# A change to a kernel

A Trainium2 kernel in raw Bass. Each change is traced through the code before it is run; then its result is given, and at the end why.

## The inputs

From the reference program:

~~~python
kernel_name = 'mk_adaln_d2_jaxref_r8_2a34aa'
~~~

The reference program's inputs, by name, type and shape:

~~~text
L0_attn_x: float32 [4, 512, 128]
L0_attn_W_qkv: float32 [128, 384]
L0_attn_W_out: float32 [128, 128]
L0_ffn_w_router: float32 [128, 8]
L0_ffn_w1: float32 [8, 128, 512]
L0_ffn_b1: float32 [8, 512]
L0_ffn_w2: float32 [8, 512, 128]
L0_ffn_b2: float32 [8, 128]
L0_c: float32 [4, 128]
L0_wmod: float32 [128, 768]
L1_attn_Wqkv: float32 [128, 384]
L1_attn_Wproj: float32 [128, 128]
L1_attn_lambda_q1: float32 [64]
L1_attn_lambda_k1: float32 [64]
L1_attn_lambda_q2: float32 [64]
L1_attn_lambda_k2: float32 [64]
L1_ffn_gate_w: float32 [8, 128]
L1_ffn_w1: float32 [8, 448, 128]
L1_ffn_w2: float32 [8, 128, 448]
L1_ffn_w3: float32 [8, 448, 128]
L1_c: float32 [4, 128]
L1_wmod: float32 [128, 768]
~~~

## The kernel

This version passes the check below. Parts that the changes do not touch are left out, as marked.

~~~python
import math
from contextlib import ExitStack
import numpy as np
import concourse.bass as bass
from concourse import mybir
F32 = mybir.dt.float32
BF16 = mybir.dt.bfloat16
I32 = mybir.dt.int32
ALU = mybir.AluOpType
ACT = mybir.ActivationFunctionType
AX = mybir.AxisListType
P = 128
B, T, D = 4, 512, 128
NI = T // P
NT = B * NI
H0, HD = 16, 8
E = 8
F0, F1 = 512, 448
EPS = 1e-5
SHIFT_A, SCALE_A, GATE_A, SHIFT_B, SCALE_B, GATE_B = range(6)
class Chain:
    def __init__(self, eng, sem, base=0):
        self.eng, self.sem, self.base, self.n = eng, sem, base, 0
    def step(self, ins):
        self.n += 1
        ins.then_inc(self.sem, 1)
    def wait(self):
        self.eng.wait_ge(self.sem, self.base + self.n)
    def link(self, ins):
        self.step(ins)
        self.wait()
# ... lines 32 to 40 stand in the diff
    ang = np.arange(T, dtype=np.float32)[:, None] * inv[None, :]
    ang = np.concatenate([ang, ang], axis=1)
    sign = np.array([-1.0] * (HD // 2) + [1.0] * (HD // 2), np.float32)
    cos, sin = np.cos(ang).astype(np.float32), (np.sin(ang) * sign).astype(np.float32)
    tok = np.stack([cos.reshape(P, NI, HD), sin.reshape(P, NI, HD)], axis=1)
    scale = np.float32(HD ** -0.5)
    feat = [np.tile((t * scale).reshape(P, NI, HD).transpose(2, 1, 0).reshape(HD, T), (H0, 1)) for t in (cos, sin)]
    return tok.astype(np.float32), np.stack(feat, axis=1).astype(np.float32)
def phase_setup_and_attention0(nc, dram, sb, ps, sem):
    x_sb, mod = sb["x"], sb["mod"]
    PS = ps
    with ExitStack() as ctx:
        def buf(name, shape, dt=F32):
            return ctx.enter_context(nc.sbuf_tensor(name, shape, dt))
        def semaphore(name):
            return taken(nc, sb, name)
# ... lines 57 to 90 left out
        x_in = [semaphore(f"x_in{b}") for b in range(B)]
        mod_in, mod1_in, attn_in, const_in = (semaphore(n) for n in ("mod_in", "mod1_in", "attn_in", "const_in"))
        squares_in, small_in = semaphore("squares_in"), semaphore("small_in")
        dve, pool = semaphore("dve_a"), semaphore("pool_a")
        silu_done, silu_spread, mod_mm, mod_raw, mod_ready = (semaphore(n) for n in (
            "silu_done", "silu_spread", "mod_mm", "mod_raw", "mod_ready"))
        var_ready, rstd_ready, h_ready, ht_mm, ht_ready = (semaphore(n) for n in (
            "var_ready", "rstd_ready", "h_ready", "ht_mm", "ht_ready"))
        q_mm, q_prod, q_rot, q_min, q_exp, qf_ready = (semaphore(n) for n in (
            "q_mm", "q_prod", "q_rot", "q_min", "q_exp", "qf_ready"))
        k_mm, k_prod, k_rot, k_min, k_exp, kf_ready, v_ready = (semaphore(n) for n in (
            "k_mm", "k_prod", "k_rot", "k_min", "k_exp", "kf_ready", "v_ready"))
        kv_mm, bd_ready, nd_mm, o_ready, ot_mm, ot_ready, out_mm, x_ready, ones_ready = (semaphore(n) for n in (
            "kv_mm", "bd_ready", "nd_mm", "o_ready", "ot_mm", "ot_ready", "out_mm", "x_ready", "ones_ready"))
        block = ctx.enter_context(nc.Block())
        @block.sync
        def _(sp):
            sp.dma_start(c_t[:], dram["c_t"]).then_inc(mod_in, 16)
            sp.dma_start(wmod[:, 0, :], dram["wmod"][:, 0, :]).then_inc(mod_in, 16)
            for b in range(B):
                sp.dma_start(x_sb[:, b * NI:(b + 1) * NI, :],
                             dram["x"][b].rearrange("(p i) d -> p i d", i=NI)).then_inc(x_in[b], 16)
            sp.dma_start(wmod[:, 1, :], dram["wmod"][:, 1, :]).then_inc(mod1_in, 16)
            sp.dma_start(sb["ident"][:], dram["ident"]).then_inc(const_in, 16)
            sp.dma_start(wq[:], dram["wq"]).then_inc(attn_in, 16)
            sp.dma_start(wkv[:], dram["wkv"]).then_inc(attn_in, 16)
            sp.dma_start(rope_f[:], dram["rope_f"]).then_inc(attn_in, 16)
            sp.dma_start(rope_t[:], dram["rope_t"]).then_inc(attn_in, 16)
            sp.dma_start(bdmask[:], dram["bdmask"]).then_inc(attn_in, 16)
            sp.dma_start(wo[:], dram["wo0"]).then_inc(attn_in, 16)
            sp.dma_start(squares_f[:], dram["squares"]).then_inc(squares_in, 16)
            for name in ("falling", "table", "router", "homes", "spare"):
                sp.dma_start(sb[name][:], dram[name]).then_inc(small_in, 16)
            sp.wait_ge(small_in, 5 * 16)
        @block.gpsimd
        def _(gp):
            nc.gpsimd.memset(v_one[:, :, :, D:], 1.0).then_inc(ones_ready, 1)
            nc.gpsimd.memset(sb["minus_half"][:], -0.5).then_inc(pool, 1)
            gp.wait_ge(pool, 1)
            for b in range(B):
                gp.wait_ge(var_ready, b + 1)
                nc.gpsimd.tensor_tensor(rstd[:, b * NI:(b + 1) * NI], veps[:, b * NI:(b + 1) * NI],
                                        sb["minus_half"][:, 0:NI], ALU.pow).then_inc(rstd_ready, 1)
            for b in range(B):
                gp.wait_ge(q_prod, 2 * b + 2)
                nc.gpsimd.tensor_tensor(qr[:, b, :], qc[:, b, :], qs[:, b, :], ALU.add).then_inc(q_rot, 1)
                gp.wait_ge(k_prod, 2 * b + 2)
                nc.gpsimd.tensor_tensor(kr[:, b], kc[:, b], ks[:, b], ALU.add).then_inc(k_rot, 1)
        @block.vector
        def _(ve):
# ... lines 141 to 162 left out
            for b in range(B):
# ... lines 164 to 170 left out
                nc.vector.tensor_scalar(veps[:, b * NI:(b + 1) * NI], mv[:, b * NI:(b + 1) * NI, 1], EPS, None,
                                        ALU.add).then_inc(var_ready, 1)
# ... lines 173 to 185 left out
            for b in range(B):
# ... lines 187 to 190 left out
                for n, dst in enumerate((kc, ks)):
                    nc.vector.tensor_tensor(
                        dst[:, b].rearrange("p i (h d) -> p i h d", d=HD),
                        PS[:, 2:2 + NI, n * D:(n + 1) * D].rearrange("p i (h d) -> p i h d", d=HD),
                        rope_t[:, n].unsqueeze(2).to_broadcast([P, NI, H0, HD]), ALU.mult).then_inc(k_prod, 1)
            ve.wait_ge(squares_in, 16)
            ch.link(nc.vector.tensor_copy(sb["squares"][:], squares_f[:]))
# ... lines 198 to 202 left out
            for b in range(B):
                ve.wait_ge(k_exp, b + 1)
                nc.vector.scalar_tensor_tensor(k_feat[:, b], kr[:, b], 0.0, ke[:, b], ALU.max, ALU.add).then_inc(kf_ready, 1)
                ve.wait_ge(q_exp, b + 1)
                nc.vector.scalar_tensor_tensor(q_feat[:, b], qr[:, b], 0.0, qe[:, b], ALU.max, ALU.add).then_inc(qf_ready, 1)
# ... lines 208 to 210 left out
            for b in range(B):
# ... lines 212 to 215 left out
                nc.vector.tensor_tensor(o[:, b].rearrange("p i (h d) -> p i h d", d=HD),
                                        nd[:, :, 0:D].rearrange("p i (h d) -> p i h d", d=HD),
                                        rden[:, b].unsqueeze(3).to_broadcast([P, NI, H0, HD]), ALU.mult).then_inc(o_ready, 1)
            for b in range(B):
# ... lines 220 to 223 left out
                nc.vector.tensor_tensor(xb, xb, upd[:, b], ALU.add).then_inc(x_ready, 1)
            ve.wait_ge(x_ready, B)
        @block.scalar
        def _(ac):
            ac.wait_ge(mod_in, 2 * 16)
            nc.scalar.activation(silu_c[:, 0, :], c_t[:, 0, :], ACT.Silu).then_inc(silu_done, 1)
            nc.scalar.activation(silu_c[:, 1, :], c_t[:, 1, :], ACT.Silu).then_inc(silu_done, 1)
            def evacuate_mod(layer, banks):
                for b in range(B):
                    b0 = banks + 2 * (b % 2)
                    flat = mod[:, layer, b].rearrange("p a d -> p (a d)")
                    ac.wait_ge(mod_mm, B * layer + b + 1)
                    nc.scalar.copy(flat[:, 0:4 * D], PS[:, b0, :]).then_inc(mod_raw, 1)
                    nc.scalar.copy(flat[:, 4 * D:], PS[:, b0 + 1, 0:2 * D]).then_inc(mod_raw, 1)
            evacuate_mod(0, 0)
            evacuate_mod(1, 0)
            for b in range(B):
                ac.wait_ge(ht_mm, b + 1)
                nc.scalar.copy(h_t[:, b, :], PS[:, 6 + b % 2, :]).then_inc(ht_ready, 1)
            ac.wait_ge(ones_ready, 1)
            for b in range(B):
                ac.wait_ge(k_mm, b + 1)
                ac.wait_ge(k_prod, 2 * b + 2)
                nc.scalar.copy(v_one[:, b, :, 0:D], PS[:, 2:2 + NI, 2 * D:3 * D]).then_inc(v_ready, 1)
            for b in range(B):
                ac.wait_ge(k_min, b + 1)
                nc.scalar.activation(ke[:, b], km[:, b], ACT.Exp).then_inc(k_exp, 1)
                ac.wait_ge(q_min, b + 1)
                nc.scalar.activation(qe[:, b], qm[:, b], ACT.Exp).then_inc(q_exp, 1)
            for b in range(B):
                ac.wait_ge(ot_mm, b + 1)
                nc.scalar.copy(o_t[:, b, :], PS[:, 4 + b % 2, :]).then_inc(ot_ready, 1)
        @block.tensor
        def _(pe):
            def mod_products(layer, banks):
                for b in range(B):
                    if b >= 2:
                        pe.wait_ge(mod_raw, 2 * (B * layer + b - 1))
                    b0 = banks + 2 * (b % 2)
# ... lines 263 to 335 left out
def phase_experts(nc, dram, sb, ps, layer):
# ... lines 337 to 339 left out
    S = most_tiles(K)
    x_sb, mod, PS, ident = sb["x"], sb["mod"], ps, sb["ident"]
    h_rows, back_rows = dram["h_rows"], dram["back_rows"]
    L = f"{layer}"
    with ExitStack() as ctx:
        def buf(name, shape, dt=F32):
            return ctx.enter_context(nc.sbuf_tensor(name + L, shape, dt))
        def semaphore(name):
            return taken(nc, sb, name + L)
# ... lines 349 to 368 left out
        base = buf("f_base", [P, E])
# ... lines 370 to 394 left out
        dve, pool = semaphore("f_dve"), semaphore("f_pool")
        (var_ready, rstd_ready, h_ready, ht_mm, ht_ready, logits_mm, shifted_ready, weight_ready, member_ready,
         ranks_mm, one_hot_ready, slots_mm, rows_ready, eid_ready, h_out, gate_ready, first_choice,
         scaled, upd_ready) = (
             semaphore("f_" + n) for n in (
# ... lines 400 to 402 left out
        hg_in = [semaphore(f"f_hg_in{q}_") for q in range(AHEAD)]
        y_out = [semaphore(f"f_y_out{q}_") for q in range(YR)]
        (hgt_mm, hgt_ready, low_mm, up_mm, low_ready, hid_ready, down_mm, y_ready, sil_ready, x_ready, out_done
         ) = (semaphore("f_" + n) for n in (
             "hgt_mm", "hgt_ready", "low_mm", "up_mm", "low_ready", "hid_ready", "down_mm", "y_ready", "sil_ready",
             "x_ready", "out_done"))
        w_a, w_b = semaphore("f_w_a"), semaphore("f_w_b")
        back_in = [semaphore(f"f_back_in{b}_") for b in range(B)]
        block = ctx.enter_context(nc.Block())
        def w_first(e):
            w = sb["w_up"][layer][0][:, bass.ds(e, 1), :].rearrange("p a f -> p (a f)")
            return w if layer else w[:, 0:F // 2]
        def w_second(e):
            w = sb["w_up"][layer][-1][:, bass.ds(e, 1), :].rearrange("p a f -> p (a f)")
# ... lines 417 to 422 stand in the diff
                             ).then_inc(h_out, 16)
            sp.wait_ge(h_out, 16 * B)
            for q in range(YR):
                sp.wait_ge(y_out[q], 16 * ((S - 1 - q) // YR + 1))
            for b in range(B):
                sp.dma_start(back[:, b * NI:(b + 1) * NI, :, :],
                             back_rows[b * T * K:(b + 1) * T * K, :].rearrange("(p i k) d -> p i k d", p=P, k=K)
                             ).then_inc(back_in[b], 16)
            if layer:
                for b in range(B):
                    sp.wait_ge(x_ready, b + 1)
                    sp.dma_start(dram["out"][b].rearrange("(p i) d -> p i d", i=NI),
                                 x_sb[:, b * NI:(b + 1) * NI, :]).then_inc(out_done, 16)
                sp.wait_ge(out_done, 16 * B)
        @block.gpsimd
        def _(gp):
            for b in range(B):
                gp.wait_ge(var_ready, b + 1)
                nc.gpsimd.tensor_tensor(rstd[:, b * NI:(b + 1) * NI], veps[:, b * NI:(b + 1) * NI],
                                        sb["minus_half"][:, 0:NI], ALU.pow).then_inc(rstd_ready, 1)
            for b in range(B):
                gp.wait_ge(scaled, b + 1)
                hb = h[:, b * NI:(b + 1) * NI, :]
                nc.gpsimd.tensor_tensor(hb, hb, mod[:, layer, b, SHIFT_B:SHIFT_B + 1, :].to_broadcast([P, NI, D]), ALU.add
                                        ).then_inc(h_ready, 1)
            def gather(s):
                if s >= AHEAD:
                    gp.wait_ge(hgt_mm, s - AHEAD + 1)
                nc.gpsimd.indirect_dma_start(
                    out=hg[s % AHEAD][:], out_offset=None, in_=h_rows[:, :],
                    in_offset=bass.IndirectOffsetOnAxis(ap=source[:, s:s + 1], axis=0)).then_inc(hg_in[s % AHEAD], 16)
            def scatter(s):
                gp.wait_ge(y_ready, s + 1)
                nc.gpsimd.indirect_dma_start(
                    out=back_rows[:, :], out_offset=bass.IndirectOffsetOnAxis(ap=home[:, s:s + 1], axis=0),
                    in_=y[s % YR][:], in_offset=None).then_inc(y_out[s % YR], 16)
            gp.wait_ge(h_out, 16 * B)
            gp.wait_ge(rows_ready, 2)
            for s in range(AHEAD):
                gather(s)
            for s in range(S):
                if s + AHEAD < S:
                    gather(s + AHEAD)
                if s >= 2:
                    scatter(s - 2)
            scatter(S - 2)
            scatter(S - 1)
            for b in range(B):
                gp.wait_ge(upd_ready, b + 1)
                xb = x_sb[:, b * NI:(b + 1) * NI, :]
                nc.gpsimd.tensor_tensor(xb, xb, upd[:, b * NI:(b + 1) * NI, :], ALU.add).then_inc(x_ready, 1)
        @block.vector
        def _(ve):
# ... lines 476 to 478 left out
            for b in range(B):
# ... lines 480 to 485 left out
                nc.vector.tensor_scalar(veps[:, b * NI:(b + 1) * NI], mv[:, b * NI:(b + 1) * NI, 1], EPS, None,
                                        ALU.add).then_inc(var_ready, 1)
# ... lines 488 to 515 left out
            else:
                nc.vector.tensor_tensor(member[:], chosen[:, 0], chosen[:, 1], ALU.add).then_inc(member_ready, 1)
# ... lines 518 to 594 left out
            def result(s, e):
# ... lines 596 to 600 left out
                else:
                    bias = sb["b2"][:, bass.ds(e, 1), :].rearrange("p a d -> p (a d)")
                    nc.vector.tensor_tensor(y[s % YR][:], PS[:, 2 + s % 2, 0:D], bias, ALU.add).then_inc(y_ready, 1)
            ve.wait_ge(sb["experts_in"][layer], 16 * sb["experts_loads"][layer])
# ... lines 605 to 635 left out
        def _(ac):
# ... lines 637 to 640 left out
            nc.scalar.activation(weight[:], shifted[:], ACT.Exp).then_inc(weight_ready, 1)
# ... lines 642 to 666 left out
            ac.wait_ge(sb["experts_in"][layer], 16 * sb["experts_loads"][layer])
# ... lines 668 to 687 left out
        def _(pe):
# ... lines 689 to 710 left out
                last = nc.tensor.matmul(rank[:, t + 1:NT + 1, :], sb["ones"],
                                        member[:, t:t + 1, :].to_broadcast([P, NT - t, E]),
                                        start=False, stop=(t == NT - 1), skip_group_check=True)
# ... lines 714 to 719 left out
            w_up, w_down = sb["w_up"][layer], sb["w_down"][layer]
# ... lines 721 to 750 left out
            pe.wait_ge(sb["experts_in"][layer], 16 * sb["experts_loads"][layer])
# ... lines 752 to 763 left out
QH, KVH = 32, 8
JH = QH // KVH
GROUPS = B * KVH
NQ = T // P
CQ, CK = 2 * D // HD, D // 2 // HD
TG = T // KVH
TH = TG // JH
PARTS = 3
ROWS = PARTS * PARTS * HD
LAMBDA_INIT = 0.8 - 0.6 * math.exp(-0.3)
UNITS = GROUPS // 2
PER_B = KVH // 2
# ... lines 776 to 783 stand in the diff
    with ExitStack() as ctx:
        def buf(name, shape, dt=F32):
            return ctx.enter_context(nc.sbuf_tensor("a_" + name, shape, dt))
        def semaphore(name):
            return taken(nc, sb, "a_" + name)
# ... lines 789 to 791 left out
        mask = buf("mask", [P, CK, TG])
        lams = buf("lams", [1, 4, KVH * HD])
        lprod = buf("lprod", [1, 2, KVH * HD])
# ... lines 795 to 804 left out
        h_t = [buf(f"h_t{q}_", [P, T]) for q in range(2)]
        part = [buf(f"part{q}_", [P, PARTS, 3, T], BF16) for q in range(2)]
        rest = [buf(f"rest{q}_", [P, 3, T]) for q in range(2)]
        v_sb = [buf(f"v_sb{q}_", [P, NI, D // 2]) for q in range(2)]
        q_u = [buf(f"q_u{r}_", [ROWS + PARTS, 2, CQ, JH, TH], BF16) for r in range(RING)]
        k_u = [buf(f"k_u{r}_", [ROWS, CK, 2 * TG], BF16) for r in range(RING)]
        k_x = [buf(f"k_x{r}_", [96, T], BF16) for r in range(RING)]
        v_g = [buf(f"v_g{r}_", [P, NQ, 32]) for r in range(2)]
# ... lines 813 to 819 stand in the diff
        r_b = buf("r_b", [P, KVH, TH])
        r_w = buf("r_w", [P, 2, T])
        at = [buf(f"at{b}_", [P, T]) for b in range(B)]
        dve, pool = semaphore("dve"), semaphore("pool")
        w_in, lam_in, var_ready, rstd_ready, scaled, h_ready = (semaphore(n) for n in (
            "w_in", "lam_in", "var_ready", "rstd_ready", "scaled", "h_ready"))
        ht_mm, ht_ready, q_mm, k_mm, v_mm = (semaphore(n) for n in ("ht_mm", "ht_ready", "q_mm", "k_mm", "v_mm"))
        hi_ready, rest_ready, mid_ready, lo_ready, v_ready = (semaphore(n) for n in (
            "hi_ready", "rest_ready", "mid_ready", "lo_ready", "v_ready"))
        parts_out = [semaphore(f"parts_out{b}_") for b in range(B)]
        stage_in = [semaphore(f"stage_in{r}_") for r in range(RING)]
        lam_sum, lam_exp, lam_mm, coef_ready, fills = (semaphore(n) for n in (
# ... lines 832 to 839 stand in the diff
        o_out = [semaphore(f"o_out{r}_") for r in range(2)]
        r_ready, r_out, r_in, n_mul, at_ready = (semaphore(n) for n in ("r_ready", "r_out", "r_in", "n_mul", "at_ready"))
        y_mm, y_ready, z_mm, upd_ready, x_ready = (semaphore(n) for n in ("y_mm", "y_ready", "z_mm", "upd_ready", "x_ready"))
        areas = ((P, slice(0, 2)), (D // 2, slice(2, 3)))
        PARTS_DMAS, STAGE_DMAS, GATHERS = 10, 4, 6
# ... lines 845 to 850 left out
        block = ctx.enter_context(nc.Block())
        @block.sync
        def _(sp):
# ... lines 854 to 856 left out
            sp.dma_start(mask[:], dram["amask"]).then_inc(lam_in, 16)
            def write_part(b, n):
                ready = (hi_ready, mid_ready, lo_ready)[n]
                sp.wait_ge(ready, 2 * b + 1)
                for half in range(2):
                    sp.dma_start(dram["q_parts"][b, n, :, :, :, half * 16:(half + 1) * 16, :].rearrange("d u g c t -> c d (u g) t"),
                                 part[b % 2][:, n, half, :].rearrange("f (u t) -> f u t", t=TG)).then_inc(parts_out[b], 16)
# ... lines 864 to 869 left out
            def stage(u):
                b, n, r = u // PER_B, u % PER_B, u % RING
                sp.wait_ge(parts_out[b], 16 * PARTS_DMAS)
                if u >= RING:
                    g = 2 * (u - RING) + 1
                    sp.wait_ge(score_mm, NE * (g + 1))
                    sp.wait_ge(cut_done, g + 1)
                sp.dma_start(q_u[r][0:ROWS].rearrange("r g c j t -> r (g c j t)"),
                             dram["q_parts"][b, :, :, n].rearrange("a d g c t -> (a d) (g c t)").unsqueeze(1)
                             .to_broadcast([PARTS * HD, PARTS, CQ * 2 * TG])).then_inc(stage_in[r], 16)
                for a in range(PARTS):
                    rows = slice(a * PARTS * HD, (a + 1) * PARTS * HD)
# ... lines 882 to 884 left out
            def values(g):
                if g % KVH == 0:
                    sp.wait_ge(parts_out[g // KVH], 16 * PARTS_DMAS)
                if g >= 2:
                    sp.wait_ge(pv_mm, NQ * (g - 1))
                sp.dma_start(v_g[g % 2][:, :, 0:HD], v_src[g]).then_inc(v_in[g % 2], 16)
# ... lines 891 to 899 left out
            def outputs(g):
                sp.wait_ge(o_copied, g + 1)
                sp.dma_start(dram["o_rows"][g], o_sb[g % 2][:]).then_inc(o_out[g % 2], 16)
            def gather(b):
                for r in range(2):
                    sp.wait_ge(o_out[r], 16 * (KVH // 2) * (b + 1))
                if b >= 2:
                    sp.wait_ge(at_ready, b - 1)
                rows = dram["o_rows"][b * KVH:(b + 1) * KVH].rearrange("n (h a r) f -> n h a r f", h=2, a=2)
                for j in range(JH):
                    sp.dma_start(l_b[b % 2][32 * j:32 * (j + 1)], rows[:, j // 2, j % 2, HD, :].rearrange("n (c t) -> c n t", t=TH)
                                 ).then_inc(o_in, 16)
                for n in range(2):
                    sp.dma_start(o_b[b % 2][:, n, :], rows[:, :, n, 0:HD, :].rearrange("n h d f -> (n h) d f")).then_inc(o_in, 16)
# ... lines 914 to 916 left out
            def factors_in(b):
# ... lines 918 to 920 left out
                for n in range(2):
                    sp.dma_start(r_w[:, n, :], dram["r_rows"][b].rearrange("g (h a) c t -> a (g h) (c t)", a=2)[n]
                                 .unsqueeze(1).to_broadcast([2 * KVH, HD, T])).then_inc(r_in, 16)
# ... lines 924 to 952 left out
        def _(gp):
            def deviations(b):
                gp.wait_ge(var_ready, b + 1)
                nc.gpsimd.tensor_tensor(rstd[:, b * NI:(b + 1) * NI], veps[:, b * NI:(b + 1) * NI],
                                        sb["minus_half"][:, 0:NI], ALU.pow).then_inc(rstd_ready, 1)
            def shift(b):
                gp.wait_ge(scaled, b + 1)
                nc.gpsimd.tensor_tensor(h[b][:], h[b][:], mod[:, 1, b, SHIFT_A:SHIFT_A + 1, :].to_broadcast([P, NI, D]),
                                        ALU.add).then_inc(h_ready, 1)
            def lowest(b):
                q = b % 2
                for n, (rows, at_) in enumerate(areas):
                    gp.wait_ge(mid_ready, 2 * b + n + 1)
                    nc.gpsimd.tensor_tensor(part[q][0:rows, 2, at_], rest[q][0:rows, at_], part[q][0:rows, 1, at_],
                                            ALU.subtract).then_inc(lo_ready, 1)
            def cut_out(g):
                r = g // 2 % RING
                if g % 2 == 0:
                    gp.wait_ge(stage_in[r], 16 * STAGE_DMAS * (g // 2 // RING + 1))
                if g >= RING:
                    gp.wait_ge(score_mm, NE * (g - RING + 1))
                nc.gpsimd.tensor_scalar(k_x[g % RING][0:ROWS, :].rearrange("r (t c) -> r t c", c=CK),
                                        k_u[r][:, :, g % 2 * TG:(g % 2 + 1) * TG].rearrange("r c t -> r t c"),
                                        1.0, 1.0, ALU.mult, ALU.mult).then_inc(cut_done, 1)
            def split_maxima(g):
                q = g % 2
                gp.wait_ge(max_done, NA * (g + 1))
                if g >= 2:
                    gp.wait_ge(max_out[q], 16 * (g // 2))
                nc.gpsimd.tensor_copy(max_p[q][:, 0, :], neg_max[q][:]).then_inc(max_step, 1)
                gp.wait_ge(max_step, 3 * g + 1)
                nc.gpsimd.tensor_tensor(max_rest[:], neg_max[q][:], max_p[q][:, 0, :], ALU.subtract).then_inc(max_step, 1)
                gp.wait_ge(max_step, 3 * g + 2)
# ... lines 986 to 999 stand in the diff
            for r in range(2):
                nc.gpsimd.memset(v_g[r][:], 0.0).then_inc(pool, 1)
                gp.wait_ge(pool, r + 1)
                nc.gpsimd.memset(v_g[r][:, :, HD:HD + 1], 1.0).then_inc(fills, 1)
            gp.wait_ge(fills, RING + 2)
# ... lines 1005 to 1009 left out
            deviations(3)
            shift(2)
            shift(3)
            for b in range(B - 1):
                lowest(b)
# ... lines 1015 to 1026 stand in the diff
                        weighted(b, n)
                    if n == 1:
                        difference(b)
            for n in range(2):
                weighted(B - 1, n)
            difference(B - 1)
            gp.wait_ge(at_ready, B)
        @block.vector
        def _(ve):
            ch = Chain(ve, dve)
            def variances(b):
# ... lines 1038 to 1043 left out
                nc.vector.tensor_scalar(veps[:, b * NI:(b + 1) * NI], mv[:, b * NI:(b + 1) * NI, 1], EPS, None,
                                        ALU.add).then_inc(var_ready, 1)
# ... lines 1046 to 1055 left out
            def remainders(b):
# ... lines 1057 to 1059 left out
                for n, (rows, at_) in enumerate(areas):
                    ve.wait_ge(hi_ready, 2 * b + n + 1)
                    nc.vector.tensor_tensor(rest[q][0:rows, at_], PS[0:rows, 3 + at_.start:3 + at_.stop, :],
                                            part[q][0:rows, 0, at_], ALU.subtract).then_inc(rest_ready, 1)
            def coefficients():
# ... lines 1065 to 1067 left out
                for j in range(JH):
                    rows = slice(32 * j, 32 * (j + 1))
                    if j % 2:
                        nc.vector.tensor_scalar(coef_p[rows], coef[rows, 0:1], LAMBDA_INIT, -(1.0 - LAMBDA_INIT),
                                                ALU.add, ALU.mult).then_inc(coef_ready, 1)
                    else:
                        nc.vector.memset(coef_p[rows], 1.0 - LAMBDA_INIT).then_inc(coef_ready, 1)
            def maximum(g, a):
                ve.wait_ge(max_mm, NA * g + a + 1)
# ... lines 1077 to 1079 left out
                for n, t in enumerate(MAX_GRANULES[a]):
                    width = 32 * (t + 1)
                    found = PS[:, a % 3, off:off + width].rearrange("p (c t) -> p c t", c=CK)
# ... lines 1083 to 1088 left out
            def factors(b):
                ve.wait_ge(o_in, 16 * GATHERS * (b + 1))
# ... lines 1091 to 1107 left out
            nc.vector.tensor_reduce(lsum[:], lprod[:], AX.X, ALU.add).then_inc(lam_sum, 1)
# ... lines 1109 to 1121 left out
            ve.wait_ge(coef_ready, JH)
            factors(B - 1)
            def residual(b):
                ve.wait_ge(z_mm, b + 1)
                nc.vector.tensor_tensor(upd(b), PS[:, 2 + b % 2, :].rearrange("p (i d) -> p i d", i=NI),
                                        mod[:, 1, b, GATE_A:GATE_A + 1, :].to_broadcast([P, NI, D]), ALU.mult).then_inc(upd_ready, 1)
                ve.wait_ge(upd_ready, b + 1)
                xb = x_sb[:, b * NI:(b + 1) * NI, :]
                nc.vector.tensor_tensor(xb, xb, upd(b), ALU.add).then_inc(x_ready, 1)
# ... lines 1131 to 1134 left out
        def _(ac):
# ... lines 1136 to 1142 left out
            def highest(b):
# ... lines 1144 to 1146 left out
                for mm, (rows, at_) in zip((q_mm, k_mm), areas):
                    ac.wait_ge(mm, b + 1)
                    nc.scalar.copy(part[q][0:rows, 0, at_], PS[0:rows, 3 + at_.start:3 + at_.stop, :]
                                   ).then_inc(hi_ready, 1)
                ac.wait_ge(v_mm, b + 1)
                nc.scalar.copy(v_sb[q][:], PS[:, 6, 0:NI * D // 2].rearrange("p (i d) -> p i d", i=NI)).then_inc(v_ready, 1)
            def middle(b):
                q = b % 2
                for n, (rows, at_) in enumerate(areas):
# ... lines 1156 to 1172 stand in the diff
                    ac.wait_ge(o_out[g % 2], 16 * (g // 2))
                nc.scalar.copy(o_sb[g % 2][:], PS[:, 7, :]).then_inc(o_copied, 1)
            rows_t(0)
            highest(0)
            rows_t(1)
# ... lines 1178 to 1185 left out
            nc.scalar.activation(lexp[:], lsum[:], ACT.Exp).then_inc(lam_exp, 1)
# ... lines 1187 to 1200 left out
        def _(pe):
# ... lines 1202 to 1225 left out
            def max_scores(g, a):
                r = g // 2 % RING
                if a == 0 and g % 2 == 0:
                    pe.wait_ge(stage_in[r], 16 * STAGE_DMAS * (g // 2 // RING + 1))
                if NA * g + a >= 3:
                    pe.wait_ge(max_done, NA * g + a - 2)
                queries = q_u[r][0:ROWS].rearrange("r g c j t -> r g (c j) t")
                off = 0
                for t in MAX_GRANULES[a]:
                    width = 32 * (t + 1)
                    last = nc.tensor.matmul(PS[:, a % 3, off:off + width], queries[:, g % 2, :, t],
                                            k_u[r][:, :, g % 2 * TG:g % 2 * TG + 4 * (t + 1)], start=True, stop=True)
# ... lines 1238 to 1271 stand in the diff
            pe.wait_ge(w_in, 2 * 16)
            for b in range(B - 1):
                transposed(b + 1)
                products(b)
            for a in range(NA):
# ... lines 1277 to 1281 left out
            for a in range(NA):
                max_scores(1, a)
            pe.wait_ge(coef_ready, JH)
            pe.wait_ge(v_ready, B)
            pe.wait_ge(rest_ready, 2 * B)
            pe.wait_ge(fills, RING + 2)
            for g in range(GROUPS):
                def rows(*which):
                    if g + 2 < GROUPS:
# ... lines 1291 to 1314 stand in the diff
                pe.wait_ge(at_ready, b + 1)
                if b >= 2:
                    pe.wait_ge(y_ready, b - 1)
                for i in range(NQ):
                    last = nc.tensor.matmul(PS[:, b % 2, i * D:(i + 1) * D], at[b][:, i * P:(i + 1) * P], wproj[:],
                                            start=True, stop=True)
                last.then_inc(y_mm, 1)
                pe.wait_ge(y_ready, b + 1)
                if b >= 2:
                    pe.wait_ge(upd_ready, b - 1)
# ... lines 1325 to 1349 stand in the diff
            "x": ctx.enter_context(nc.sbuf_tensor("x_sb", [P, NT, D], F32)),
            "mod": ctx.enter_context(nc.sbuf_tensor("mod", [P, 2, B, 6, D], F32)),
            "ident": ctx.enter_context(nc.sbuf_tensor("ident", [P, P], F32)),
            "minus_half": ctx.enter_context(nc.sbuf_tensor("minus_half", [P, NT], F32)),
# ... lines 1354 to 1360 stand in the diff
        sb["squares"] = squares
        for n, name in enumerate(("below", "ones", "ident_b", "mask")):
            sb[name] = squares[:, n, :]
        sb["router"] = keep("router", [P, 2, E])
        sb["homes"] = keep("homes", [P, 2, 3, NT])
        sb["spare"] = keep("spare", [P, most_tiles(2)])
        sb["experts_in"] = [ctx.enter_context(nc.semaphore(f"experts_in{n}")) for n in range(2)]
# ... lines 1368 to 1374 stand in the diff
                def now(name, shape):
                    return inner.enter_context(nc.sbuf_tensor(name, shape, F32))
# ... lines 1377 to 1393 stand in the diff
    perm = np.arange(D).reshape(H0, 2, HD // 2)[:, ::-1, :].reshape(D)
    wqkv0 = a["L0_attn_W_qkv"]
    wq, wk, wv = wqkv0[:, 0:D], wqkv0[:, D:2 * D], wqkv0[:, 2 * D:]
    rope_t, rope_f = rope_constants()
    head = np.arange(D) // HD
    bdmask = np.concatenate([head[:, None] == head[None, :], head[:, None] == np.arange(H0)[None, :]], axis=1)
    out = {
        "x": a["L0_attn_x"],
        "c_t": np.stack([a["L0_c"].T, a["L1_c"].T], axis=1),
        "wmod": np.stack([a["L0_wmod"], a["L1_wmod"]], axis=1),
        "wq": np.stack([wq, wq[:, perm]], axis=1),
        "wkv": np.stack([wk, wk[:, perm], wv], axis=1),
        "wo0": a["L0_attn_W_out"],
        "rope_t": rope_t, "rope_f": rope_f,
        "bdmask": bdmask.astype(np.float32),
        "ident": np.eye(P, dtype=np.float32),
    }
    out["falling"] = np.tile(np.arange(E, 0, -1, dtype=np.float32), (P, 1))
    out["table"] = np.tile(np.concatenate([np.arange(16) * P, np.arange(P)]).astype(np.float32), (P, 1))
    above = np.triu(np.ones((P, P)), 1)
    token = np.arange(B * T).reshape(B, P, NI).transpose(1, 0, 2).reshape(P, NT)
# ... lines 1415 to 1426 stand in the diff
    out["b1_0"], out["b2_0"] = a["L0_ffn_b1"].reshape(E, 4, F0 // 4).transpose(2, 0, 1), a["L0_ffn_b2"]
    out["wqkv1"], out["wproj"] = a["L1_attn_Wqkv"], a["L1_attn_Wproj"]
    out["lams"] = np.stack([a[f"L1_attn_lambda_{n}"] for n in ("q1", "q2", "k1", "k2")])[None]
    out["w1_1"] = a["L1_ffn_w1"].transpose(2, 0, 1)
    out["w3_1"] = a["L1_ffn_w3"].transpose(2, 0, 1)
    out["w2_1"] = a["L1_ffn_w2"].transpose(2, 0, 1).reshape(4, F1 // 4, E, D).transpose(1, 2, 0, 3)
    return {k: np.ascontiguousarray(v) for k, v in out.items()}
SCRATCH = {
    "h_rows": (B * T, D), "back_rows": (2 * B * T + most_tiles(2) * P, D),
    "q_parts": (B, PARTS, HD, PER_B, 2, CQ, TG), "k_parts": (B, PARTS, HD, PER_B, CK, 2 * TG), "v_rows": (B, T, D // 2),
    "r_rows": (B, KVH, JH, CQ, TH), "m_rows": (2, PARTS, P, TH), "o_rows": (GROUPS, P, T),
}
SPLIT = ("q_parts", "k_parts", "m_rows")
def kernel(**inputs):
# ... lines 1441 to 1444 left out
    dram = {k: nc.dram_tensor(f"in_{k}", v.shape, mybir.dt.from_np(v.dtype), kind="ExternalInput").ap()
            for k, v in arrays.items()}
    for k, shape in SCRATCH.items():
        dram[k] = nc.dram_tensor(f"scratch_{k}", shape, BF16 if k in SPLIT else F32).ap()
    dram["out"] = nc.dram_tensor("out", (B, T, D), F32, kind="ExternalOutput").ap()
# ... lines 1450 to 1452 left out
~~~

## The check

Each version is built for the chip and then run in the instruction-level simulator with its race detector on. The run must end, and the outputs must be finite and agree with the reference within bounds. A version can fail by a data race, a semaphore race, a deadlock, NaN or inf, wrong values, a read of memory that it has not written, or a refusal by the build. The simulator fills memory that was never written with NaN and refuses most reads of bytes that still belong to an earlier tile.

## Change 1, to the kernel above

~~~diff
--- before.py
+++ after.py
@@ -32,9 +32,8 @@
 def taken(nc, sb, name):
     sb["taken"].append(nc.alloc_semaphore(name))
     return sb["taken"][-1]
-def end_phase(nc, sb):
-    nc.clear_and_free_semaphores(sb["taken"])
-    nc.all_engine_barrier()
+def end_phase(sb):
+    sb["earlier"] += sb["taken"]
     sb["taken"] = []
 def rope_constants():
     inv = (1.0 / np.float32(500000.0) ** (np.arange(0, HD, 2, dtype=np.float32) / np.float32(HD))).astype(np.float32)
@@ -417,6 +416,18 @@
             return w if layer else w[:, F // 2:]
         @block.sync
         def _(sp):
+            loaded = sb["experts_in"][layer]
+            if layer == 0:
+                sp.dma_start(sb["w_up"][0][0][:], dram["w1_0"]).then_inc(loaded, 16)
+                sp.dma_start(sb["w_down"][0][:], dram["w2_0"]).then_inc(loaded, 16)
+                sp.dma_start(sb["b1"][:], dram["b1_0"]).then_inc(loaded, 16)
+                sp.dma_start(sb["b2"][:], dram["b2_0"].unsqueeze(0).to_broadcast([P, E, D])).then_inc(loaded, 16)
+            else:
+                for dst, name in zip(sb["w_up"][1], ("w1_1", "w3_1")):
+                    sp.dma_start(dst[:], dram[name]).then_inc(loaded, 16)
+                for half in range(2):
+                    sp.dma_start(sb["w_down"][1][0:F1 // 4, half * (E // 2):(half + 1) * (E // 2)],
+                                 dram["w2_1"][:, half * (E // 2):(half + 1) * (E // 2)]).then_inc(loaded, 16)
             for b in range(B):
                 sp.wait_ge(h_ready, b + 1)
                 sp.dma_start(h_rows[b * T:(b + 1) * T, :].rearrange("(p i) d -> p i d", i=NI), h[:, b * NI:(b + 1) * NI, :]
@@ -776,8 +787,9 @@
 RING = 3
 MASKED = -3.0e38
 MAX_GRANULES = [(15,), (14,), (13,), (12,), (11, 3), (10, 4), (9, 5), (8, 6), (7, 2, 1, 0)]
-EXP_TILES = [(0, [0, 1]), (0, [2, 3]), (1, [0, 1]), (1, [2, 3]), (2, [0, 1, 2, 3]), (3, [0, 1, 2, 3])]
-NA, NE = len(MAX_GRANULES), len(EXP_TILES)
+SLOTS = [(kb, tq) for kb in range(NQ) for tq in range(kb, NQ)]
+FIRST = [SLOTS.index((kb, kb)) for kb in range(NQ)]
+NA, NE = len(MAX_GRANULES), len(SLOTS) // 2
 NORM_AT = 3
 def phase_attention1(nc, dram, sb, ps):
     x_sb, mod, PS, ident = sb["x"], sb["mod"], ps, sb["ident"]
@@ -813,7 +825,7 @@
         neg_max = [buf(f"neg_max{r}_", [P, TH]) for r in range(2)]
         max_rest = buf("max_rest", [P, TH])
         max_p = [buf(f"max_p{r}_", [P, PARTS, TH], BF16) for r in range(2)]
-        prob = [[buf(f"prob{r}_{kb}_", [P, JH, CQ, TH - 4 * kb]) for kb in range(NQ)] for r in range(2)]
+        prob = [buf(f"prob{r}_", [P, len(SLOTS), JH, 4, CQ]) for r in range(2)]
         o_sb = [buf(f"o_sb{r}_", [P, T]) for r in range(2)]
         o_b = [buf(f"o_b{r}_", [P, 2, T]) for r in range(2)]
         l_b = [buf(f"l_b{r}_", [P, KVH, TH]) for r in range(2)]
@@ -832,8 +844,8 @@
             "lam_sum", "lam_exp", "lam_mm", "coef_ready", "fills"))
         max_mm, max_done, max_step, mparts_ready, cut_done = (semaphore(n) for n in (
             "max_mm", "max_done", "max_step", "mparts_ready", "cut_done"))
-        score_mm, exp_done, pv_mm, o_copied, o_in = (semaphore(n) for n in (
-            "score_mm", "exp_done", "pv_mm", "o_copied", "o_in"))
+        score_mm, exp_done, masked, pv_mm, o_copied, o_in = (semaphore(n) for n in (
+            "score_mm", "exp_done", "masked", "pv_mm", "o_copied", "o_in"))
         v_in = [semaphore(f"v_in{r}_") for r in range(2)]
         max_out = [semaphore(f"max_out{r}_") for r in range(2)]
         max_in = [semaphore(f"max_in{r}_") for r in range(2)]
@@ -986,14 +998,17 @@
                 nc.gpsimd.tensor_copy(max_p[q][:, 1, :], max_rest[:]).then_inc(max_step, 1)
                 gp.wait_ge(max_step, 3 * g + 3)
                 nc.gpsimd.tensor_tensor(max_p[q][:, 2, :], max_rest[:], max_p[q][:, 1, :], ALU.subtract).then_inc(mparts_ready, 1)
+            def causal(g, kb):
+                gp.wait_ge(exp_done, NE * g + FIRST[kb] // 2 + 1)
+                block_p = prob[g % 2][:, FIRST[kb]].rearrange("p j t c -> p j (t c)")
+                nc.gpsimd.affine_select(out=block_p, in_=block_p, pattern=[[0, JH], [1, P]], compare_op=ALU.is_ge, fill=0.0,
+                                        base=0, channel_multiplier=-1).then_inc(masked, 1)
             def weighted(b, n):
                 gp.wait_ge(r_in, 32 * (b + 1))
                 nc.gpsimd.tensor_tensor(o_b[b % 2][:, n, :], o_b[b % 2][:, n, :], r_w[:, n, :], ALU.mult).then_inc(n_mul, 1)
             def difference(b):
                 gp.wait_ge(n_mul, 2 * (b + 1))
-                nc.gpsimd.tensor_tensor(at[b][:].rearrange("p (t c) -> p c t", c=CQ),
-                                        o_b[b % 2][:, 0, :].rearrange("p (c t) -> p c t", t=TH),
-                                        o_b[b % 2][:, 1, :].rearrange("p (c t) -> p c t", t=TH), ALU.add).then_inc(at_ready, 1)
+                nc.gpsimd.tensor_tensor(at[b][:], o_b[b % 2][:, 0, :], o_b[b % 2][:, 1, :], ALU.add).then_inc(at_ready, 1)
             for r in range(RING):
                 nc.gpsimd.memset(k_x[r][64:96, :], 1.0).then_inc(fills, 1)
             gp.wait_ge(fills, RING)
@@ -1015,12 +1030,16 @@
             cut_out(0)
             cut_out(1)
             split_maxima(0)
+            nc.clear_and_free_semaphores(sb["earlier"])
             lowest(B - 1)
             for g in range(GROUPS):
+                if g + 1 < GROUPS:
+                    split_maxima(g + 1)
+                causal(g, 0)
                 if g + 2 < GROUPS:
                     cut_out(g + 2)
-                if g + 1 < GROUPS:
-                    split_maxima(g + 1)
+                for kb in range(1, NQ):
+                    causal(g, kb)
                 if g >= KVH:
                     b, n = g // KVH - 1, g % KVH - NORM_AT - 3
                     if 0 <= n < 2:
@@ -1156,17 +1175,13 @@
                     ac.wait_ge(rest_ready, 2 * b + n + 1)
                     nc.scalar.copy(part[q][0:rows, 1, at_], rest[q][0:rows, at_]).then_inc(mid_ready, 1)
             def exponentials(g, e):
-                kb, heads = EXP_TILES[e]
-                width = T - kb * P
-                per = 512 // width
-                banks = len(heads) // per
                 ac.wait_ge(score_mm, NE * g + e + 1)
                 if e == 0 and g >= 2:
                     ac.wait_ge(pv_mm, NQ * (g - 1))
                 b0 = 3 + 2 * (e % 2)
-                nc.scalar.activation(
-                    prob[g % 2][kb][:, heads[0]:heads[-1] + 1].rearrange("p j c t -> p (j c t)").rearrange("p (n w) -> p n w", n=banks),
-                    PS[:, b0:b0 + banks, 0:per * width], ACT.Exp, scale=HD ** -0.5).then_inc(exp_done, 1)
+                nc.scalar.activation(prob[g % 2][:, 2 * e:2 * e + 2].rearrange("p s j t c -> p (s j) t c"),
+                                     PS[:, b0:b0 + 2, :].rearrange("p s (j c t) -> p (s j) t c", j=JH, t=4),
+                                     ACT.Exp, scale=HD ** -0.5).then_inc(exp_done, 1)
             def copy_outputs(g):
                 ac.wait_ge(pv_mm, NQ * (g + 1))
                 if g >= 2:
@@ -1238,34 +1253,26 @@
                     off += width
                 last.then_inc(max_mm, 1)
             def scores(g, e):
-                kb, heads = EXP_TILES[e]
-                width = T - kb * P
-                per = 512 // width
                 if e == 0:
                     pe.wait_ge(max_in[g % 2], 16 * loads(g))
                     pe.wait_ge(cut_done, g + 1)
                 if NE * g + e >= 2:
                     pe.wait_ge(exp_done, NE * g + e - 1)
-                queries = q_u[g // 2 % RING][:].rearrange("r g c j t -> r g j c t")[:, g % 2, :, :, 4 * kb:]
-                for n in range(len(heads) // per):
-                    j = heads[0] + n * per
-                    nc.tensor.matmul(PS[:, 3 + 2 * (e % 2) + n, 0:per * width], k_x[g % RING][0:ROWS + PARTS, kb * P:(kb + 1) * P],
-                                     queries[:, j:j + per], start=True, stop=False)
-                for n in range(len(heads) // per):
-                    found = PS[:, 3 + 2 * (e % 2) + n, 0:per * width].rearrange("p (j c t) -> p j c t", j=per, c=CQ)
-                    last = nc.tensor.matmul(found[:, :, :, 0:4], sb["ident_b"],
-                                            sb["mask"].rearrange("p (c t) -> p c t", c=CQ).unsqueeze(1).to_broadcast([P, per, CQ, 4]),
-                                            start=False, stop=True)
+                queries = q_u[g // 2 % RING][:].rearrange("r g c j t -> r g j c t")
+                for n, (kb, tq) in enumerate(SLOTS[2 * e:2 * e + 2]):
+                    last = nc.tensor.matmul(PS[:, 3 + 2 * (e % 2) + n, :], k_x[g % RING][0:ROWS + PARTS, kb * P:(kb + 1) * P],
+                                            queries[:, g % 2, :, :, 4 * tq:4 * tq + 4], start=True, stop=True)
                 last.then_inc(score_mm, 1)
             def values(g, kb):
-                pe.wait_ge(exp_done, NE * g + (2, 4, 5, 6)[kb])
+                pe.wait_ge(masked, NQ * g + kb + 1)
+                pe.wait_ge(exp_done, NE * g + (FIRST[kb] + NQ - kb - 1) // 2 + 1)
                 if kb == 0:
                     pe.wait_ge(v_in[g % 2], 16 * loads(g))
                     if g >= 1:
                         pe.wait_ge(o_copied, g)
                 for j in range(JH):
-                    last = nc.tensor.matmul(PS[32 * j:32 * (j + 1), 7, :].rearrange("p (c t) -> p c t", t=TH)[:, :, 4 * kb:],
-                                            v_g[g % 2][:, kb, :], prob[g % 2][kb][:, j],
+                    last = nc.tensor.matmul(PS[32 * j:32 * (j + 1), 7, kb * P:].rearrange("p (q f) -> p q f", f=P), v_g[g % 2][:, kb, :],
+                                            prob[g % 2][:, FIRST[kb]:FIRST[kb] + NQ - kb, j].rearrange("p q a b -> p q (a b)"),
                                             start=(kb == 0), stop=(kb == NQ - 1), tile_position=(0, 32 * j))
                 last.then_inc(pv_mm, 1)
             transposed(0)
@@ -1291,24 +1298,23 @@
                         for a in which:
                             max_scores(g + 2, a)
                 scores(g, 0)
+                rows(0)
                 scores(g, 1)
+                rows(1)
                 if g >= 1:
-                    values(g - 1, 2)
-                    values(g - 1, 3)
-                rows(0, 1)
+                    for kb in range(1, NQ):
+                        values(g - 1, kb)
+                rows(2)
                 scores(g, 2)
-                rows(2)
+                rows(3, 4)
                 scores(g, 3)
-                rows(3)
+                rows(5)
                 values(g, 0)
-                rows(4)
+                rows(6)
                 scores(g, 4)
-                rows(5)
-                values(g, 1)
-                scores(g, 5)
-                rows(6, 7, 8)
-            values(GROUPS - 1, 2)
-            values(GROUPS - 1, 3)
+                rows(7, 8)
+            for kb in range(1, NQ):
+                values(GROUPS - 1, kb)
             pe.wait_ge(max_done, NA * GROUPS)
             pe.wait_ge(exp_done, NE * GROUPS)
             for b in range(B):
@@ -1325,25 +1331,6 @@
                 for i in range(NQ):
                     last = nc.tensor.matmul(PS[:, 2 + b % 2, i * D:(i + 1) * D], y_t(b)[:, i, :], wproj[:], start=True, stop=True)
                 last.then_inc(z_mm, 1)
-def load_experts0(nc, dram, sb):
-    with nc.Block() as block:
-        @block.sync
-        def _(sp):
-            done = sb["experts_in"][0]
-            sp.dma_start(sb["w_up"][0][0][:], dram["w1_0"]).then_inc(done, 16)
-            sp.dma_start(sb["w_down"][0][:], dram["w2_0"]).then_inc(done, 16)
-            sp.dma_start(sb["b1"][:], dram["b1_0"]).then_inc(done, 16)
-            sp.dma_start(sb["b2"][:], dram["b2_0"].unsqueeze(0).to_broadcast([P, E, D])).then_inc(done, 16)
-def load_experts1(nc, dram, sb):
-    with nc.Block() as block:
-        @block.sync
-        def _(sp):
-            done = sb["experts_in"][1]
-            for dst, name in zip(sb["w_up"][1], ("w1_1", "w3_1")):
-                sp.dma_start(dst[:], dram[name]).then_inc(done, 16)
-            for half in range(2):
-                sp.dma_start(sb["w_down"][1][0:F1 // 4, half * (E // 2):(half + 1) * (E // 2)],
-                             dram["w2_1"][:, half * (E // 2):(half + 1) * (E // 2)]).then_inc(done, 16)
 def build(nc, dram, upto=9):
     with ExitStack() as ctx:
         sb = {
@@ -1354,7 +1341,7 @@
         }
         def keep(name, shape, dt=F32):
             return ctx.enter_context(nc.sbuf_tensor(name, shape, dt))
-        sb["taken"] = []
+        sb["taken"], sb["earlier"] = [], []
         sb["falling"] = keep("falling", [P, E])
         sb["table"] = keep("table", [P, TABLE])
         squares = keep("squares", [P, 4, P], BF16)
@@ -1368,7 +1355,7 @@
         sb["experts_loads"] = [4, 4]
         ps = ctx.enter_context(nc.psum_tensor("banks", [P, 8, 512], F32))
         phase_setup_and_attention0(nc, dram, sb, ps, None)
-        end_phase(nc, sb)
+        end_phase(sb)
         sb["w_up"], sb["w_down"] = [None, None], [None, None]
         if upto >= 2:
             with ExitStack() as inner:
@@ -1377,17 +1364,15 @@
                 sb["w_up"][0] = [now("w1_0", [P, E, F0])]
                 sb["w_down"][0] = now("w2_0", [P, E, 4, D])
                 sb["b1"], sb["b2"] = now("b1_0", [P, E, 4]), now("b2_0", [P, E, D])
-                load_experts0(nc, dram, sb)
                 phase_experts(nc, dram, sb, ps, 0)
-            end_phase(nc, sb)
+            end_phase(sb)
         if upto >= 3:
             phase_attention1(nc, dram, sb, ps)
-            end_phase(nc, sb)
+            end_phase(sb)
         if upto >= 4:
             with ExitStack() as inner:
                 sb["w_up"][1] = [inner.enter_context(nc.sbuf_tensor(n, [P, E, F1], F32)) for n in ("w1_1", "w3_1")]
                 sb["w_down"][1] = inner.enter_context(nc.sbuf_tensor("w2_1", [P, E, 4, D], F32))
-                load_experts1(nc, dram, sb)
                 phase_experts(nc, dram, sb, ps, 1)
 def layouts(inputs):
     a = {k: np.asarray(v) for k, v in inputs.items()}
@@ -1415,12 +1400,11 @@
     row = np.stack([token, 2 * token, 2 * token + 1], axis=1)
     out["homes"] = np.stack([row // PIECE, row % PIECE], axis=1).astype(np.float32)
     out["spare"] = 2 * B * T + np.arange(most_tiles(2) * P, dtype=np.float32).reshape(-1, P).T
-    late = np.arange(P)[:, None, None] > np.arange(4)[None, None, :] * CQ + np.arange(CQ)[None, :, None]
     key = np.arange(4)[None, :] * CK + np.arange(CK)[:, None]
     amask = np.zeros((P, CK, TG))
     amask[:, :, TG - 4:] = (key[None] > (np.arange(P) // JH)[:, None, None]) * MASKED
     out["amask"] = amask.astype(np.float32)
-    out["squares"] = np.stack([above, np.ones((P, P)), np.eye(P), late.reshape(P, P) * MASKED], axis=1).astype(np.float32)
+    out["squares"] = np.stack([above, np.ones((P, P)), np.eye(P), np.zeros((P, P))], axis=1).astype(np.float32)
     out["router"] = np.stack([a["L0_ffn_w_router"], a["L1_ffn_gate_w"].T], axis=1)
     out["w1_0"] = a["L0_ffn_w1"].transpose(1, 0, 2)
     out["w2_0"] = a["L0_ffn_w2"].reshape(E, 4, F0 // 4, D).transpose(2, 0, 1, 3)
~~~

### Trace

1. Hunks in order.
- `end_phase`: the clear and `all_engine_barrier` go; names collect in `sb["earlier"]`.
- `phase_experts`, sync: takes over the expert loads (`w_up`, `w_down`, `b1`, `b2`, semaphore `experts_in`).
- Constants: `EXP_TILES` becomes `SLOTS`/`FIRST`; `NE` becomes `len(SLOTS) // 2`.
- `prob`: one tile per ring slot, `[P, 10, 4, 4, 32]`.
- New semaphore `masked`.
- Pool: new `causal` in place on `prob`; `difference` loses its transposition; `clear_and_free_semaphores(sb["earlier"])` after `split_maxima(0)`; loop reordered.
- `exponentials`: two slots per call, banks `3 + 2 * (e % 2)` and the next.
- `scores`: same banks, mask matmul gone. `values`: bank 7 with a new column order, and waits on `masked`.
- PE loop: reordered. `load_experts0/1` removed. `late` mask replaced by zeros.

2. Constants by hand. `NQ` = 4. `SLOTS` = (0,0)(0,1)(0,2)(0,3)(1,1)(1,2)(1,3)(2,2)(2,3)(3,3), ten entries, `FIRST` = [0, 4, 7, 9], `NE` = 5. The old `NE` was 6. `CQ` = 32, `TH` = 16, `JH` = 4. `prob` holds 10·512 = 5120 elements per partition; the old tiles held 128·(16+12+8+4) = 5120. Space is unchanged.

3. Shapes of `scores` and `exponentials`. The moving operand `queries[:, g % 2, :, :, 4 * tq:4 * tq + 4]` is 75 × 4 × 32 × 4, giving 512 columns into one full bank, which is the Trainium skill's per-matmul limit. Activation reads `[P, 2, 512]` as (s j) t c = 8 × 4 × 32; s step 512 equals 4 times j step 128, so the merge is regular. The output has the same 8 × 4 × 32 shape. `start=True, stop=True` suits a single matmul per bank. Shapes hold.

4. Does `causal` mask the right elements? The old mask used key > t·32 + c. The new block is flattened to (t c), index i = t·32 + c, and the selection keeps i − p ≥ 0, otherwise 0. These agree. `prob` is SBUF, so Pool may touch it. Its waits are 5g+1, 5g+3, 5g+4, 5g+5 for slots 0, 4, 7, 9, produced by e = 0, 2, 3, 4. Correct.

5. Does `values` read complete probabilities? Its `exp_done` waits are 5g + 2, 4, 5, 5 for last slots 3, 6, 8, 9, whose e values are 1, 3, 4, 4. It also waits `masked` at 4g+kb+1. Reuse of `prob[g % 2]` waits `pv_mm` at `NQ * (g - 1)`, the end of group g−2. Closed for `prob`.

6. Column order after `values`. Output column is tq·128 + t·32 + c, which is token order, so `difference` may add straight through. Is the divisor still aligned? `l_b` splits the sum row as (c t), and `r_w` reads `r_rows` back as the flat (c t), so the split is a round trip if the unseen middle of `factors` is elementwise. `coef_p` depends only on j. No fault is shown there.

7. PSUM reuse between `scores` and `exponentials`. Both choose banks by `e % 2` alone: e = 0, 2, 4 use banks 3 and 4; e = 1, 3 use 5 and 6. The guard is `if NE * g + e >= 2: pe.wait_ge(exp_done, NE * g + e - 1)`, which says that the tile two places back has been read. With six tiles per group the bank pair alternated across the group edge. With five, does it still?
- g = 0, e = 2: wait 1, so e = 0 is read; banks 3, 4 free. Good.
- g = 0, e = 4: wait 3, so e = 2 is read; banks 3, 4 free. Good.
- g = 1, e = 0: wait 4, so activations (0,0) to (0,3) are done. The target is banks 3, 4, last written by `scores(0, 4)` and read by activation (0,4), which makes `exp_done` 5. The wait is one short.
- g = 1, e = 1: wait 5; banks 5, 6 were last read by (0,3). Good.
- g = 16, e = 0: wait 80 − 1 = 79, while the reader of banks 3, 4 is number 80. The same at every edge up to g = 31, where the wait is 154 and 155 is needed.

8. Can another wait before `scores(1, 0)` supply the missing order? It waits `max_in[1]`, which comes through `split_maxima(1)`; Pool runs that at the top of its g = 0 trip, before any `causal(0, ·)`. `split_maxima(1)` waits `max_done` and earlier Pool steps, not `exp_done`. The sync lines that load the maxima are left out, but nothing printed makes them depend on activation (0,4). `cut_done` ≥ 2 comes from `cut_out(1)` before the loop. Between `scores(0, 4)` and `scores(1, 0)` PE issues only `rows(7, 8)`, whose waits are on `max_done` and, for a = 0, `stage_in`. The `values(0, 1..3)` calls, which do need e = 4, come after `scores(1, 1)`. So nothing in the printed lines orders the activation (0,4) read before the `scores(1, 0)` write.

9. The effect. Activation (0,4) starts on `score_mm` 5 and reads 1024 elements per partition from banks 3 and 4, while PE may start a `start=True` matmul into bank 3. The Trainium skill's PSUM page says that the hardware does not arbitrate between TensorE writes and ScalarE reads of one bank × quadrant; it raises a collision and the reads are mostly wrong. The race detector needs only the missing order, so it does not depend on the schedule.

10. Remaining places: deadlock. In trip g Pool's `split_maxima(g+1)` needs maxima issued in PE trip g−1; `values(g-1, 0)` in that trip needs `causal(g-1, 0)` after `split_maxima(g)`, which needs PE trip g−2. `cut_out(g+2)` waits `score_mm` at 5g, all of group g−1. The chain always steps back. No cycle appears in the printed lines.

11. Semaphore clearing. `sb["earlier"]` at the clear holds the first two phases' names. Pool reaches it after `split_maxima(0)`, well inside the third block. Whether block exit is a barrier is not printed, but the old `end_phase` also cleared directly after a block, before its own barrier. Layer 1's reuse of those numbers comes a block later. No definite fault is shown.

12. Expert loads. Printed PE, vector and scalar code waits on `experts_in` at 16·4, and each layer issues four DMAs of 16. Counts agree. `squares` slot 3 becomes unread zeros, which is harmless.

13. Weighing: shapes, masking, `prob` hand-offs and queue order hold. The odd `NE` breaks the two-deep bank alternation at each group edge, and `scores(1, 0)` against the activation of (0,4) on banks 3 and 4 is unordered. Wrong values could follow from the same cause, but the detector should meet the overlap first. The forecast is a data race.

Verdict before the run: it fails with a data race (chance of passing: 5 in 100).

### Result

The version failed with a data race.

~~~text
PsumBankConflict: PSUM bank conflict (core 0): Activation READ(banks) and the earlier PE WRITE(banks) both use PSUM bank 3, partitions 0-31, and nothing orders them: the earlier instruction is PE instruction #500 and engine Activation is only synchronized with PE instructions through #493.
Prior Instruction I-7048 :  PE Matmult wait:S[a_exp_done]>=4 out=[dt.float32@banks_set+1536:[[4096, 128], [1, 512]]] in=[dt.bfloat16@a_q_u0__set+2048:[[4096, 75], [16, 4], [64, 32], [1, 4]], dt.bfloat16@a_k_x1__set:[[512, 75], [1, 128]]] start_tensor_calc=True stop_tensor_calc=True tile_size=(128, 128) tile_position=(0, 0) 
Current Instruction I-6433 : ACT Activation wait:S[a_score_mm]>=5 out=[dt.float32@a_prob0__set+4096:[[5120, 128], [1, 1024]]] in=[dt.float32@banks_set+1536:[[4096, 128], [128, 8], [1, 4], [4, 32]], 0, 0.3535533905932738, 0] func=ActivationFunctionType.Exp  update:S[a_exp_done]++1
~~~

## Trying a fix

Step 7 found this. The "Prior" line is PE `scores(1, 0)`: `a_k_x1_`, wait 4, `banks_set+1536`, bank 3. The "Current" line is activation (0,4): wait 5, `a_prob0_` offset 4096, slot 8. Both sides need banks alternating on the running tile number `NE * g + e`.

~~~diff
--- before.py
+++ after.py
@@ -1179,5 +1179,5 @@
                 if e == 0 and g >= 2:
                     ac.wait_ge(pv_mm, NQ * (g - 1))
-                b0 = 3 + 2 * (e % 2)
+                b0 = 3 + 2 * ((NE * g + e) % 2)
                 nc.scalar.activation(prob[g % 2][:, 2 * e:2 * e + 2].rearrange("p s j t c -> p (s j) t c"),
                                      PS[:, b0:b0 + 2, :].rearrange("p s (j c t) -> p (s j) t c", j=JH, t=4),
@@ -1261,5 +1261,5 @@
                 queries = q_u[g // 2 % RING][:].rearrange("r g c j t -> r g j c t")
                 for n, (kb, tq) in enumerate(SLOTS[2 * e:2 * e + 2]):
-                    last = nc.tensor.matmul(PS[:, 3 + 2 * (e % 2) + n, :], k_x[g % RING][0:ROWS + PARTS, kb * P:(kb + 1) * P],
+                    last = nc.tensor.matmul(PS[:, 3 + 2 * ((NE * g + e) % 2) + n, :], k_x[g % RING][0:ROWS + PARTS, kb * P:(kb + 1) * P],
                                             queries[:, g % 2, :, :, 4 * tq:4 * tq + 4], start=True, stop=True)
                 last.then_inc(score_mm, 1)
~~~

Tile m now reuses the banks of tile m - 2, whose activation makes `exp_done` m - 1, exactly the existing guard. `scores(1, 0)` takes banks 5 and 6, last read by (0,3), covered by wait 4. Writer and reader agree, and no wait or space changes, so no deadlock is added. Maxima stay in banks 0 to 2, values in bank 7. The risk is a hidden fault in the semaphore clear or the left-out scalar loop. Chance of passing: 82 in 100.

The patched version passed the check.

The pass confirms that the patched order satisfies the check; the patched version was not run on a chip. The patch cures the fault by restoring the two-tile bank distance, adds no wait and takes back no part of the change. Neither hunk was run alone. Another place to mend is the guard in `scores`: a wait of `NE * g` at `e == 0`, `g >= 1`, but it would give up the overlap of that matmul with the preceding activation; it was not run.

## Why change 1 failed

A count wait by itself protects a bank only if the bank's last reader makes one of the increments counted or is ordered before one of them. The guard `pe.wait_ge(exp_done, NE * g + e - 1)` counts tiles across groups and leaves the latest one uncounted, so neighbouring tiles need different bank pairs. Before the change, `NE` = 6 was even, and the parity of `e` supplied that at group edges too.

A chip could be harmed: the Trainium skill's PSUM page says that a TensorE write and a ScalarE read of one bank and quadrant at once raise an error and corrupt the read; a matmul that runs first overwrites scores not yet read.

The trace in hindsight. Steps 7 and 8 decided it: the one-short wait and the absence of any other printed wait to supply the order.

Step 10 is false in part: "which needs PE trip g−2" for the maxima behind `split_maxima(g)` fails at g = 1, where `max_scores(1, a)` is issued before the PE loop. The first clause, that `split_maxima(g+1)` needs maxima issued in PE trip g−1, fails at g = 0 for the same reason. The backward chain still holds.

Step 8 is false in one detail: it says that the `values(0, 1..3)` calls need e = 4. `values(0, 1)` waits `exp_done` at 4 and `masked` at 2, so it needs only e = 3, as step 5 counted; `values(0, 2)` and `values(0, 3)` wait for 5. All three calls come after `scores(1, 1)`, so the conclusion stands.

Step 8 rested in part on left-out sync lines for the maxima's loading, and step 6 on the left-out middle of `factors`; step 11 left block exit open. The patched version changes none of these places and passes, so the check finds no fault in them.

To carry over. When a change alters how many tiles a group has, recheck every buffer or bank chosen by the parity of the in-group index against a wait that counts tiles across groups: an odd count makes the last tile of one group and the first of the next share a slot.
